# A change to a kernel

A Trainium2 kernel in raw Bass. Each change is traced through the code before it is run; then its result is given, and at the end why.

## The inputs

From the reference program:

~~~python
kernel_name = 'mk_flamingo_gated_d2_seqx_r8_786ae6'
~~~

The reference program's inputs, by name, type and shape:

~~~text
x: float32 [16, 56, 128]
ctx_1024: float32 [16, 1500, 128]
mask_BxS2_ff1: float32 [16, 1500]
mask_BxS2_if1: int32 [16, 1500]
g_xattn: float32 [2]
g_ffn: float32 [2]
L0_xattn_wq: float32 [128, 128]
L0_xattn_wk: float32 [128, 128]
L0_xattn_wv: float32 [128, 128]
L0_xattn_ln_gamma: float32 [128]
L0_xattn_ln_beta: float32 [128]
L0_xattn_dense_w: float32 [128, 128]
L0_xattn_dense_b: float32 [128]
L0_ffn_w_gate: float32 [512, 128]
L0_ffn_w_up: float32 [512, 128]
L0_ffn_w_down: float32 [128, 512]
L1_xattn_W_q: float32 [128, 128]
L1_xattn_b_q: float32 [128]
L1_xattn_W_k: float32 [128, 128]
L1_xattn_b_k: float32 [128]
L1_xattn_W_v: float32 [128, 128]
L1_xattn_b_v: float32 [128]
L1_xattn_W_o: float32 [128, 128]
L1_xattn_b_o: float32 [128]
L1_ffn_gate_w: float32 [8, 128]
L1_ffn_w1: float32 [512, 8, 128]
L1_ffn_b1: float32 [8, 512]
L1_ffn_w2: float32 [128, 8, 512]
L1_ffn_b2: float32 [8, 128]
~~~

## The kernel

This version passes the check below. Parts that the changes do not touch are left out, as marked.

~~~python
from contextlib import ExitStack
import concourse.bass as bass
from concourse import mybir
ALU = mybir.AluOpType
ACT = mybir.ActivationFunctionType
AX = mybir.AxisListType
F32 = mybir.dt.float32
BF16 = mybir.dt.bfloat16
I32 = mybir.dt.int32
B, S, D = 16, 56, 128
S2 = 1500
H, DK = 16, 8
T, TK = 12, 125
GT, NG = 4, 3
NT = B // 2
HALF = 64
ND = B * S // 128
COLS = NT * 128
INNER = 512
FC = INNER // 128
E = 8
HQ = H * S
HQ2 = HQ // 2
CH = HQ // 128
KC = 3
KCW = S2 // KC
PAIRW = 2 * S
PW = 32
NPAIR = H // 2
SLOTS = 2 * NG
KVW = D + H
EPS_LN, EPS_IN = 1e-5, 1e-6
ROUND = 12582912.0
SCALE = 1.0 / float(DK) ** 0.5
KEY_PART = (0, 0, 0, 1, 1, 2)
QUERY_PART = (0, 1, 2, 0, 1, 0)
STACK = len(KEY_PART)
ROWS = 2 * DK
STRIDE = 8
ONES = 0
TWO_ONES = 1.0 + 127 * 2.0 ** -16
KSW = NPAIR * S2 + 128 - TK
MXS = [f"MX{n}" for n in range(CH * KC)]
PLACES = [["MX0", "MX1", "V0"], ["MX2", "MX3", "MX4"], ["DEN", None, "V1"], ["MX5", "MX6", "V2"],
          ["MX7", "WO", "K0"], ["MX8", "MX9", "MX10"], ["MX11", "MX12", "K1"], ["MX13", "MX14", "MX15"],
          ["MX16", "MX17", "K2"], ["MX18", "MX19", "MX20"], [None, None, None], ["SH", None, None]]
ALL = [u for places in PLACES for u in places if u]
ENDS = ["DEN", "WO"]
EARLY = ["K0", "K1", "K2", "V0", "V1", "V2", "K0'", "K1'", "K2'"]
REST_LATER = 3
def kind(unit):
    return "side" if unit[0] in "KV" else "aux"
def units(w, of=None):
    if not isinstance(w, int):
        now = ALL
    elif w < 0:
        now = EARLY + MXS + ["SH"]
    elif w >= B - 1:
        now = ENDS
    else:
        now = [u for u in ALL if not (w == 0 and u in ENDS) and not (w == B - 2 and u[0] == "K")]
    return [u for u in now if of is None or kind(u) == of]
def count_at(w, unit):
    k = kind(unit)
    n = units(w, k).index(unit)
    if isinstance(w, int):
        return 0, n + sum(len(units(j, k)) for j in range(-1, w))
    each = len(units(w, k))
    return each, n + len(units(-1, k)) + len(units(0, k)) - each
def filled(w, unit):
    m, c = count_at(w, unit)
    return c + 1 if m == 0 else w * m + (c + 1)
def bank_of(w, unit):
    return 6 if kind(unit) == "side" else 4 + count_at(w, unit)[1] % 2
def free_of(w, unit):
    return "side_free" if kind(unit) == "side" else f"aux_free{bank_of(w, unit)}"
def emptied(w, unit):
    m, c = count_at(w, unit)
    if kind(unit) == "aux":
        m, c = m // 2, c // 2
    return c + 1 if m == 0 else w * m + (c + 1)
def loads(b, par, n=1):
    return 8 * n * b + (16 - 8 * par) * n
def in_pairs(eng, body, pairs):
    body(0)
    with eng.Fori(1, pairs - 1) as i:
        body(i)
    body(pairs - 1)
def build(nc, xh, ctxT, m0, m1, gates, rows, bq, bk, wkv0, wq0, dense0, wg0, wu0, wd0, wq1, wk1, wv1, wo1,
          gatew, w1, b1, w2, b2, bv, ident_in, hmask_in, hmask1_in, pmask_in,
          den_sel_in, rank_in, out):
    with ExitStack() as ctx:
        def sb(name, shape, dt=F32):
            return ctx.enter_context(nc.sbuf_tensor(name, shape, dt))
        sems = {}
        def sem(name):
            if name not in sems:
                sems[name] = ctx.enter_context(nc.semaphore(name))
            return sems[name]
# ... lines 100 to 102 left out
        att = sb("att", [128, NT, D])
        xT = sb("xT", [128, COLS])
        qT = sb("qT", [128, COLS])
        stats = sb("stats", [128, NT, 6])
# ... lines 107 to 123 left out
        GAMMA, BETA, DENSE_B, B_O = range(4)
# ... lines 125 to 152 left out
        KN = arena[:, 0:3072].rearrange("p (s t d) -> p s t d", s=6, t=GT)
        VN = arena[:, 3072:6216].rearrange("p (s t d) -> p s t d", s=6, t=GT)
        SQ = arena[:, 6216:8264].rearrange("p (s n) -> p s n", s=2)
# ... lines 156 to 174 left out
        KP = [[sb(f"KP{n}_{k}", [128, S2], BF16) for k in range(3)] for n in range(2)]
        krest = kvall[:, :, :].rearrange("p b n -> p (b n)")[:, 0:S2]
        QP = [wgub[:].rearrange("p k n -> p (k n)"), xqb[:].rearrange("p t d -> p (t d)"), xqT[:]]
        QD = [[sb(f"QD{n}_{k}", [128, 2, S], BF16) for k in range(3)] for n in range(2)]
        KSF = [sb("KS0", [128, KSW // 2 + 1])[:], arena[:, 0:KSW // 2 + 1]]
        KS = [k.bitcast(BF16)[:, 0:KSW] for k in KSF]
        two_ones = sb("two_ones", [128, 1])
        QS = [sb(f"QS{n}", [128, HQ], BF16)[:] for n in range(2)]
        Qb = [sb(f"Qb{n}", [128, H, S], BF16) for n in range(2)]
        Vp = [sb(f"Vp{n}", [128, T, NPAIR, PW]) for n in range(2)]
        P = [sb(f"P{n}", [128, HQ]) for n in range(2)]
        mx = sb("mx", [128, CH, KC])
        mneg = sb("mneg", [128, CH], BF16)
        O = sb("O", [128, 2 * PAIRW])
        rden = sb("rden", [128, 2 * PAIRW])
        On = sb("On", [128, 2 * PAIRW])
        gw_sb = sb("gw_sb", [128, E])
        b1_sb = [sb(f"b1_{n}", [128, FC]) for n in range(2)]
        b2_sb = sb("b2_sb", [ND * E, ND, D])
        w1_sb = [wgu[:, n, :] for n in range(2)]
        w2_sb = [silu[:, n, :].rearrange("p (c d) -> p c d", c=FC) for n in range(2)]
        pr = sb("pr", [128, NT, E])
        pc = sb("pc", [128, NT, E])
        ph = sb("ph", [128, NT, E])
# ... lines 199 to 204 left out
        ps = ctx.enter_context(nc.psum_tensor("ps", [128, 8, 512], F32))
        ps2 = ps[:, :, :].rearrange("p b n -> p (b n)")
        def bank4(k):
            return ps2[:, 512 * k:512 * k + 1024].rearrange("p (t d) -> p t d", t=NT)
        mixed = nc.dram_tensor("mixed", (B, H * S, DK), F32, kind="Internal").ap()
        x_flat = nc.dram_tensor("x_flat", (B * S, D), F32, kind="Internal").ap()
        pg_flat = nc.dram_tensor("pg_flat", (B * S, E), F32, kind="Internal").ap()
        block = ctx.enter_context(nc.Block())
        def bc(ap, n, shape):
            return ap.unsqueeze(n).broadcast_to(shape)
        @block.sync
        def _(sp):
# ... lines 217 to 224 left out
            def load_ctx0(b, par, wait):
                if wait:
                    sp.wait_ge(sem("y_ready"), NG * (b - 1))
                sp.dma_start(cT[par][:], ctxT[:, bass.ds(b * S2, S2)]).then_inc(sem(f"ctx0_in{par}"), 16)
            def pair0(i):
                for par in range(2):
                    load_ctx0(2 * i + par, par, not (isinstance(i, int) and i == 0))
            pair0(0)
            with sp.Fori(1, B // 2) as i:
                pair0(i)
            for dst, src in ((dense_sb[:], dense0), (wgu[:, 0, :], wg0), (wgu[:, 1, :], wu0), (wdn[:], wd0),
                             (mi[0:TK, :], m1), (hmask1[:], hmask1_in), (pmask[:], pmask_in),
                             (bv_sb[:], bv), (bq_sb[:], bq), (bk_sb[:], bk), (wq1_sb[:], wq1), (wk1_sb[:], wk1),
                             (wv1_sb[:], wv1), (wo1_sb[:], wo1), (den_sel[:], den_sel_in), (rank[:], rank_in),
                             (gw_sb[:], gatew), (b2_sb[:], b2)):
                sp.dma_start(dst, src).then_inc(sem("late_in"), 16)
            for par in range(2):
# ... lines 242 to 254 left out
            def load_ctx1(w, par):
                sp.wait_ge(sem("side_ready"), filled(w - 1, "V2"))
                sp.dma_start(cT[par][:], ctxT[:, bass.ds((w + 2) * S2, S2)]).then_inc(sem(f"ctx1_in{par}"), 16)
            def spread(rows, j):
                return rows[1 + j:128:STRIDE, :]
# ... lines 260 to 272 left out
            def pair1(i):
                fixed = isinstance(i, int)
                for par in range(2):
                    w = 2 * i + par
                    if not (fixed and w + 2 >= B):
                        load_ctx1(w, par)
                    if not (fixed and w == B - 1):
                        stack(w + 1, 1 - par, fixed and w == 0)
            stack(0, 0, True)
            in_pairs(sp, pair1, B // 2)
            def experts(i):
                for par in range(2):
                    e = 2 * i + par
                    first = isinstance(i, int) and i == 0
                    if not first:
                        sp.wait_ge(sem("h_ready"), 8 * (e - 1))
                    sp.dma_start(w1_sb[par], w1[:, bass.ds(e * INNER, INNER)]).then_inc(sem(f"w1_in{par}"), 16)
                    sp.dma_start(b1_sb[par][:], b1[:, bass.ds(e * FC, FC)]).then_inc(sem(f"b1_in{par}"), 16)
                    if not first:
                        sp.wait_ge(sem("down_ready"), 2 * (e - 1))
                    sp.dma_start(w2_sb[par], w2[:, bass.ds(e * INNER, INNER)]).then_inc(sem(f"w2_in{par}"), 16)
# ... lines 294 to 308 left out
        LATE = 18 * 16
        @block.tensor
        def _(pe):
            def transpose_tiles(src, bank, done):
                for t in range(NT):
                    ins = nc.tensor.transpose(bank4(bank)[:, t, :], src[:, t, :], ident[:])
                    if t % 4 == 3:
                        ins.then_inc(sem(done), 1)
            def project_tiles(lhs, ready, w, bank, done):
                for t in range(NT):
                    if t % 4 == 0:
                        pe.wait_ge(sem(ready), t // 4 + 1)
                    ins = nc.tensor.matmul(bank4(bank)[:, t, :], lhs[:, 128 * t:128 * t + 128], w,
                                           start=True, stop=True)
                ins.then_inc(sem(done), 1)
# ... lines 324 to 326 left out
            pe.wait_ge(sem("setup_in"), 80)
            project_tiles(xT, "xT0_ready", wq0_sb[:], 2, "q0_ps")
            def y_group(b, par, g, first):
                n = NG * b + g
# ... lines 331 to 340 left out
                for t in range(GT):
                    c0 = (GT * g + t) * TK
                    ins = nc.tensor.matmul(ps2[0:TK, 1024 * g + 256 * t:1024 * g + 256 * t + 256],
                                           cT[par][:, c0:c0 + TK], wkv[:].rearrange("p k d -> p (k d)"),
                                           start=True, stop=True)
                ins.then_inc(sem("y_ready"), 1)
            def kv_group(b, par, g, first):
                n = NG * b + g
                if g == 0 and not first:
                    pe.wait_ge(sem("kv_read"), b - 1)
                pe.wait_ge(sem("kp_ready"), n + 1)
                pe.wait_ge(sem("vn_ready"), n + 1)
                pe.wait_ge(sem("emc_ready"), n + 1)
                s6 = NG * par + g
                for t in range(GT):
                    ins = nc.tensor.matmul(ps[:, 6 + par, 0:D + 2], KN[0:TK, s6, t, :], VN[0:TK, s6, t, 0:D + 2],
                                           start=(g == 0 and t == 0), stop=(g == NG - 1 and t == GT - 1))
                ins.then_inc(sem("kv_done"), 1)
# ... lines 359 to 364 left out
            def pair(i):
                first = isinstance(i, int) and i == 0
                last = isinstance(i, int) and i == B // 2 - 1
                for g in range(NG):
                    y_group(2 * i + 1, 1, g, False)
                    kv_group(2 * i, 0, g, first)
                for g in range(NG):
                    if not last:
                        y_group(2 * i + 2, 0, g, False)
                    kv_group(2 * i + 1, 1, g, first)
            in_pairs(pe, pair, B // 2)
            def fill(w, unit, b, par):
                bank = bank_of(w, unit)
                before = emptied(w, unit) - 1
                if not isinstance(before, int) or before > 0:
                    pe.wait_ge(sem(free_of(w, unit)), before)
                if unit[0] == "K":
                    k = int(unit[1])
                    if k == 0:
                        if isinstance(b, int) and b == 0:
                            pe.wait_ge(sem("late_in"), LATE)
                        pe.wait_ge(sem(f"ctx1_in{par}"), loads(b, par))
                    ins = nc.tensor.matmul(ps[:, bank, 0:KCW], wk1_sb[:], cT[par][:, KCW * k:KCW * k + KCW],
                                           start=True, stop=True)
                elif unit[0] == "V":
                    g = int(unit[1])
                    for t in range(GT):
                        c0 = (GT * g + t) * TK
                        ins = nc.tensor.matmul(ps[0:TK, bank, 128 * t:128 * t + 128], cT[par][:, c0:c0 + TK],
                                               wv1_sb[:], start=True, stop=True)
                elif unit[:2] == "MX":
                    c, k = divmod(int(unit[2:]), KC)
                    if c == 0 and k == 0:
                        pe.wait_ge(sem("qb_ready"), b + 1)
                        pe.wait_ge(sem("kp1_ready"), KC * (b + 1))
                    q = Qb[par][:].rearrange("p h s -> p (h s)")
                    ins = nc.tensor.matmul(ps[:, bank, 0:KCW], q[:, 128 * c:128 * c + 128],
                                           KP[par][0][:, KCW * k:KCW * k + KCW], start=True, stop=True)
                elif unit == "SH":
                    pe.wait_ge(sem("mneg_ready"), b + 1)
                    for c in range(CH):
                        for k in range(2):
                            lo, hi = max(128 * c, HQ2 * k), min(128 * c + 128, HQ2 * k + HQ2)
                            if lo < hi:
                                r = ONES + 32 * k
                                ins = nc.tensor.matmul(ps[r:r + 1, bank, lo - HQ2 * k:hi - HQ2 * k],
                                                       mneg[:, c:c + 1], identb[:, lo - 128 * c:hi - 128 * c],
                                                       start=True, stop=True)
                elif unit == "DEN":
                    pe.wait_ge(sem("o_ready"), b + 1)
                    ins = nc.tensor.matmul(ps[:, bank, 0:2 * PAIRW], den_sel[:], O[:], start=True, stop=True)
                else:
                    pe.wait_ge(sem("on_ready"), b + 1)
                    for c in range(2):
                        for k in range(2):
                            lhs = On[:, PAIRW * c + S * k:PAIRW * c + S * k + S]
                            ins = nc.tensor.matmul(ps[HALF * par:HALF * par + S, bank, 0:D], lhs,
                                                   wo1_sb[:, 2 * c + k, :], start=(c + k == 0), stop=(c + k == 2))
                ins.then_inc(sem(kind(unit) + "_ready"), 1)
            pe.wait_ge(sem("kv_read"), B)
            for b in range(B):
                t, r = b // 2, HALF * (b % 2)
                ins = nc.tensor.matmul(ps[r:r + HALF, t // 3, KVW * (t % 3):KVW * (t % 3) + KVW],
                                       qT[:, HALF * b:HALF * b + HALF], kvall[:, b, :], start=True, stop=True)
            ins.then_inc(sem("nd_ready"), 1)
            pe.wait_ge(sem("wabs_ready"), 1)
            nc.tensor.matmul(ps[:, 3, 0:3], onesf[:], wabs[:], start=True, stop=True).then_inc(sem("wsum_ps"), 1)
            pe.wait_ge(sem("kept_ready"), 1)
            nc.tensor.matmul(ps[:, 0, 0:B], onesf[0:TK, :], kept[0:TK, :], start=True,
                             stop=True).then_inc(sem("kept_ps"), 1)
            for unit in EARLY[0:3]:
                fill(-1, unit, 0, 0)
            pe.wait_ge(sem("mix_in"), 32)
            transpose_tiles(att, 4, "attT_ps")
            project_tiles(xT, "attT_ready", dense_sb[:], 1, "dense_ps")
            for unit in EARLY[3:6]:
                fill(-1, unit, 0, 0)
            pe.wait_ge(sem("xq_ready"), 1)
            for t in range(NT):
                ins = nc.tensor.transpose(ps[:, 4, :].bitcast(BF16)[:, 128 * t:128 * t + 128], xqb[:, t, :], identb[:])
            ins.then_inc(sem("xqT_ps"), 1)
            pe.wait_ge(sem("side_free"), emptied(-1, "V2"))
            fill(-1, EARLY[6], 1, 1)
            pe.wait_ge(sem("xqT_ready"), 1)
            pe.wait_ge(sem("wq_ready"), 1)
            for t in range(NT):
                for k in range(2):
                    if t >= 2:
                        pe.wait_ge(sem("hid_ready"), t - 1)
                    ins = nc.tensor.matmul(ps[:, 2 * k + t % 2, :], xqT[:, 128 * t:128 * t + 128], wgub[:, k, :],
                                           start=True, stop=True)
                ins.then_inc(sem("gu_ps"), 1)
            fill(-1, EARLY[7], 1, 1)
            for t in range(NT):
                pe.wait_ge(sem("hq_ready"), t + 1)
                if t >= 2:
                    pe.wait_ge(sem("hqT_ready"), t - 1)
                for c in range(FC):
                    ins = nc.tensor.transpose(ps[:, 4 + t % 2, :].bitcast(BF16)[:, 128 * c:128 * c + 128],
                                              hqb[:, t, 128 * c:128 * c + 128], identb[:])
                ins.then_inc(sem("hqT_ps"), 1)
            for t in range(NT):
                pe.wait_ge(sem("hqT_ready"), t + 1)
                for c in range(FC):
                    ins = nc.tensor.matmul(bank4(0)[:, t, :], hqT[:, t, c, :], wdnb[:, c, :],
                                           start=(c == 0), stop=(c == FC - 1), skip_group_check=True)
            ins.then_inc(sem("ffn_ps"), 1)
            fill(-1, EARLY[8], 1, 1)
            pe.wait_ge(sem("ln_done"), 2)
            transpose_tiles(xn, 0, "xT1_ps")
            for k in range(2):
                pe.wait_ge(sem("xT1_ready"), k + 1)
                ins = nc.tensor.matmul(ps[:, 2 + k, :], wq1_sb[:], xT[:, 512 * k:512 * k + 512], start=True,
                                       stop=True).then_inc(sem("q1_ps"), 1)
            def scores(b, par, t, k, first):
                n = b * T + t
                if t == 0 and k == 0:
                    pe.wait_ge(sem(f"stacked{par}"), loads(b, par, 2 * STACK))
                    pe.wait_ge(sem(free_of(b - 1, "SH")), emptied(b - 1, "SH"))
                if k == 0 and not (first and t < 2):
                    pe.wait_ge(sem("p_ready"), n - 1)
                for p in range(4 * k, 4 * k + 4):
                    c0 = S2 * p + TK * t
                    ins = nc.tensor.matmul(ps[:, 2 * (t % 2) + k, PAIRW * (p % 4):PAIRW * (p % 4) + PAIRW],
                                           KS[par][:, c0:c0 + 128], QS[par][:, PAIRW * p:PAIRW * p + PAIRW],
                                           start=True, stop=True)
                if k == 1:
                    ins.then_inc(sem("sc_ready"), 1)
            def weigh(b, par, t, first):
                n = b * T + t
                pe.wait_ge(sem("p_ready"), n + 1)
                if t == 0 and not (first and par == 0):
                    pe.wait_ge(sem("o_ready"), b)
                for p in range(NPAIR):
                    r, c = PW * (p % 4), PAIRW * (p // 4)
                    ins = nc.tensor.matmul(ps[r:r + PW, 7, c:c + PAIRW], Vp[par][0:TK, t, p, :],
                                           P[t % 2][0:TK, PAIRW * p:PAIRW * p + PAIRW],
                                           start=(t == 0 and p < 4), stop=(t == T - 1), skip_group_check=True)
                ins.then_inc(sem("pv_done"), 1)
            def window(w, par, first_pair):
                def unit_at(t, place):
                    unit = PLACES[t][place]
                    if unit in units(w):
                        b = w - 1 if unit in ENDS else w + 2 if unit[0] == "K" else w + 1
                        fill(w, unit, b, par if unit[0] == "K" else 1 - par)
                first = first_pair and par == 0
                for t in range(T):
                    scores(w, par, t, 0, first)
                    unit_at(t, 0)
                    scores(w, par, t, 1, first)
                    unit_at(t, 1)
                    if t > 0:
                        weigh(w, par, t - 1, first_pair)
                    elif not first:
                        weigh(w - 1, 1 - par, T - 1, first_pair)
                    unit_at(t, 2)
            pe.wait_ge(sem("filled"), 1)
            for unit in MXS + ["SH"]:
                fill(-1, unit, 0, 0)
            def pair1(i):
                fixed = isinstance(i, int)
                for par in range(2):
                    window(2 * i + par, par, fixed and i == 0)
            in_pairs(pe, pair1, B // 2)
            weigh(B - 1, 1, T - 1, False)
            fill(B, "DEN", B - 1, 1)
            fill(B, "WO", B - 1, 1)
            pe.wait_ge(sem("ln_done"), 3)
            transpose_tiles(xn, 0, "xT2_ps")
            for t in range(NT):
                if t % 4 == 0:
                    pe.wait_ge(sem("xT2_ready"), t // 4 + 1)
                ins = nc.tensor.matmul(ps[:, 6, E * t:E * t + E], xT[:, 128 * t:128 * t + 128], gw_sb[:],
                                       start=True, stop=True)
            ins.then_inc(sem("logit_ps"), 1)
            def up(e, par, first):
                pe.wait_ge(sem(f"w1_in{par}"), loads(e, par))
                xv = xT[:].rearrange("p (b q) -> p b q", q=HALF)
                for c in range(FC):
                    for k in range(2):
                        u = 2 * c + k
                        if not (first and u < 4):
                            pe.wait_ge(sem("h_ready"), 8 * e + u - 3)
                        nc.tensor.matmul(ps[:, u % 4, 0:8 * S], w1_sb[par][:, 128 * c:128 * c + 128],
                                         xv[:, 8 * k:8 * k + 8, 0:S], start=True, stop=True).then_inc(sem("up_ps"), 1)
            def down(e, par, first):
                pe.wait_ge(sem(f"w2_in{par}"), loads(e, par))
                pe.wait_ge(sem("h_ready"), 8 * e + 8)
                for k in range(2):
                    if not first:
                        pe.wait_ge(sem("moe_done"), 2 * e + k - 3)
                    for t in range(min(4, ND - 4 * k)):
                        for c in range(FC):
                            lhs = hT[:, par, c, 512 * k + 128 * t:512 * k + 128 * t + 128]
                            ins = nc.tensor.matmul(ps[:, 4 + 2 * par + k, 128 * t:128 * t + 128], lhs,
                                                   w2_sb[par][:, c, :], start=(c == 0), stop=(c == FC - 1),
                                                   skip_group_check=True)
                    ins.then_inc(sem("down_ready"), 1)
            def second_biases():
                pe.wait_ge(sem("pgd_in"), 16)
                pe.wait_ge(sem("pg_ready"), 1)
                nc.tensor.transpose(ps[0:ND * E, 7, 0:128], pgd[:].rearrange("p t e -> p (t e)"),
                                    ident[:]).then_inc(sem("pgT_ps"), 1)
                pe.wait_ge(sem("pgT_ready"), 1)
                for k in range(2):
                    ins = nc.tensor.matmul(ps[:, 6 + k, 0:128 * min(4, ND - 4 * k)], pgT[:], b2_sb[:, 4 * k:min(ND, 4 * k + 4), :],
                                           start=True, stop=True)
                ins.then_inc(sem("b2_ps"), 1)
            up(0, 0, True)
            def pair2(i):
                fixed = isinstance(i, int)
                first, last = fixed and i == 0, fixed and i == E // 2 - 1
                up(2 * i + 1, 1, False)
                if first:
                    second_biases()
                down(2 * i, 0, first)
                if not last:
                    up(2 * i + 2, 0, False)
                if first:
                    pe.wait_ge(sem("b2_done"), 1)
                down(2 * i + 1, 1, first)
            in_pairs(pe, pair2, E // 2)
        @block.scalar
        def _(act):
            def ln_std(n, eps):
                act.wait_ge(sem("ln_var"), n)
                nc.scalar.activation(sd[:], mv[:, :, 1], ACT.Sqrt, bias=eps[:]).then_inc(sem("ln_std"), 1)
            def copy_halves(dst, bank, done, ready):
                for k in range(2):
                    act.wait_ge(sem(done), k + 1)
                    nc.scalar.copy(dst[:, 512 * k:512 * k + 512], ps[:, bank + k, :]).then_inc(sem(ready), 1)
            def fill_ones(n):
                nc.scalar.copy(KSF[n], two_ones[:].broadcast_to([128, KSW // 2 + 1])).then_inc(sem(f"ks{n}_ready"), 1)
            act.wait_ge(sem("setup_done"), 1)
            fill_ones(0)
            ln_std(1, eps_ln)
            copy_halves(xT, 0, "xT0_ps", "xT0_ready")
            ln_std(2, eps_in)
            copy_halves(qT, 4, "q0T_ps", "q0T_ready")
            def square(b, par, g, first_pair):
                n, k = NG * b + g, NG * par + g
                act.wait_ge(sem("y_ready"), n + 1)
                if not (first_pair and k < 2):
                    act.wait_ge(sem("ss_ready"), n - 1)
                nc.scalar.activation(SQ[0:TK, k % 2, :], ps2[0:TK, 1024 * g:1024 * g + 1024], ACT.Square,
                                     scale=float(D) ** -0.5).then_inc(sem("sq_ready"), 1)
            def deviation(n, k):
                act.wait_ge(sem("ss_ready"), n + 1)
                nc.scalar.activation(sdk[0:TK, k % 2, :], ss[0:TK, k % 2, :], ACT.Sqrt,
                                     bias=eps_in[0:TK, :]).then_inc(sem("sdk_ready"), 1)
            def values(n, k):
                act.wait_ge(sem("kn_ready"), n + 1)
                act.wait_ge(sem("emc_ready"), n + 1)
                for t in range(GT):
                    c0 = 1024 * (k % NG) + 256 * t + D
                    ins = nc.scalar.activation(VN[0:TK, k, t, 0:D], ps2[0:TK, c0:c0 + D], ACT.Copy,
                                               scale=VN[0:TK, k, t, D + 2:D + 3])
                ins.then_inc(sem("vn_ready"), 1)
            def pair(i):
                first = isinstance(i, int) and i == 0
                for par in range(2):
                    for g in range(NG):
                        k = NG * par + g
                        n = NG * (2 * i + par) + g
                        square(2 * i + par, par, g, first)
                        if not (first and k < 1):
                            values(n - 1, (k - 1) % SLOTS)
                        deviation(n, k)
            in_pairs(act, pair, B // 2)
            values(NG * B - 1, SLOTS - 1)
            act.wait_ge(sem("setup_in"), 80)
            nc.scalar.activation(th[:], gate_sb[:], ACT.Tanh).then_inc(sem("th_ready"), 1)
            def values1(w, g, b, par):
                act.wait_ge(sem("side_ready"), filled(w, f"V{g}"))
                if g == 0 and not (isinstance(b, int) and b < 2):
                    act.wait_ge(sem("pv_done"), T * (b - 1))
                nc.scalar.copy(Vp[par][0:TK, GT * g:GT * g + GT, :, 1:1 + 2 * DK],
                               ps[0:TK, bank_of(w, f"V{g}"), :].rearrange("p (t j d) -> p t j d", t=GT, j=NPAIR)
                               ).then_inc(sem("side_free"), 1)
            def key_part1(w, unit, b, par):
                k = int(unit[1])
                act.wait_ge(sem("side_ready"), filled(w, unit))
                nc.scalar.activation(KP[par][0][:, KCW * k:KCW * k + KCW], ps[:, bank_of(w, unit), 0:KCW],
                                     ACT.Identity, bias=bk_sb[:]).then_inc(sem("kp1_ready"), 1)
            def key_part2(w, prime, b, par):
                act.wait_ge(sem("side_free"), emptied(w, "K2" + prime))
                nc.scalar.copy(KP[par][1][:], krest).then_inc(sem("kp2_ready"), 1)
            act.wait_ge(sem("filled"), 1)
            for unit in EARLY[0:3]:
                key_part1(-1, unit, 0, 0)
            key_part2(-1, "", 0, 0)
            copy_halves(xT, 4, "attT_ps", "attT_ready")
            values1(-1, 0, 0, 0)
            ln_std(3, eps_in)
            values1(-1, 1, 0, 0)
            values1(-1, 2, 0, 0)
            ln_std(4, eps_ln)
            act.wait_ge(sem("xqT_ps"), 1)
            nc.scalar.copy(xqT[:], ps[:, 4, :].bitcast(BF16)).then_inc(sem("xqT_ready"), 1)
            key_part1(-1, EARLY[6], 1, 1)
            act.wait_ge(sem("cgu_ready"), 1)
            for t in range(NT):
                act.wait_ge(sem("gu_ps"), t + 1)
                if t >= 2:
                    act.wait_ge(sem("hid_ready"), t - 1)
                nc.scalar.activation(silu[:, t % 2, :], ps[:, t % 2, :], ACT.Silu,
                                     scale=cg[:, t:t + 1]).then_inc(sem("silu_ready"), 1)
            key_part1(-1, EARLY[7], 1, 1)
            for t in range(NT):
                act.wait_ge(sem("hqT_ps"), t + 1)
                nc.scalar.copy(hqT[:, t, :, :].rearrange("p c n -> p (c n)"),
                               ps[:, 4 + t % 2, :].bitcast(BF16)[:, 0:INNER]).then_inc(sem("hqT_ready"), 1)
            key_part1(-1, EARLY[8], 1, 1)
            ln_std(5, eps_ln)
            copy_halves(xT, 0, "xT1_ps", "xT1_ready")
            for k in range(2):
                act.wait_ge(sem("q1_ps"), k + 1)
                nc.scalar.activation(qT[:, 512 * k:512 * k + 512], ps[:, 2 + k, :], ACT.Identity,
                                     bias=bq_sb[:]).then_inc(sem("q1T_ready"), 1)
            key_part2(-1, "'", 1, 1)
            act.wait_ge(sem("hqT_ps"), NT)
            act.wait_ge(sem("hq_ready"), NT)
            fill_ones(1)
            def exponentials(b, par, t, first):
                n = b * T + t
                act.wait_ge(sem("sc_ready"), n + 1)
                if not (first and t < 2):
                    act.wait_ge(sem("pv_done"), n - 1)
                act.wait_ge(sem("kb_ready"), 1)
                src = ps[0:TK, 2 * (t % 2):2 * (t % 2) + 2, 0:HQ2]
                nc.scalar.activation(P[t % 2][0:TK, :].rearrange("p (k n) -> p k n", k=2), src, ACT.Exp,
                                     scale=kscale[0:TK, bass.ds(n, 1)],
                                     bias=kbias[0:TK, bass.ds(n, 1)]).then_inc(sem("p_ready"), 1)
            def take_sums(b):
                act.wait_ge(sem("pv_done"), T * (b + 1))
                if not (isinstance(b, int) and b == 0):
                    act.wait_ge(sem("on_ready"), b)
                nc.scalar.copy(O[:], ps[:, 7, 0:2 * PAIRW]).then_inc(sem("o_ready"), 1)
            def pair1(i):
                fixed = isinstance(i, int)
                for par in range(2):
                    w = 2 * i + par
                    has = units(w)
                    for t in range(T):
                        exponentials(w, par, t, fixed and w == 0)
                        if t == 0 and "DEN" in has:
                            take_sums(w - 1)
                        unit = PLACES[t][2]
                        if t == 10 and "K2" in has:
                            key_part2(w, "", w + 2, par)
                        elif unit not in has:
                            continue
                        elif unit[0] == "V":
                            values1(w, int(unit[1]), w + 1, 1 - par)
                        elif unit[0] == "K":
                            key_part1(w, unit, w + 2, par)
            in_pairs(act, pair1, B // 2)
            take_sums(B - 1)
            ln_std(6, eps_ln)
            copy_halves(xT, 0, "xT2_ps", "xT2_ready")
            act.wait_ge(sem("logit_ready"), 1)
            nc.scalar.activation(pr[:], pr[:], ACT.Exp).then_inc(sem("pexp_ready"), 1)
            def inner(e, par, first_pair):
                act.wait_ge(sem(f"b1_in{par}"), loads(e, par))
                for u in range(8):
                    c, k = divmod(u, 2)
                    act.wait_ge(sem("up_ps"), 8 * e + u + 1)
                    if u == 0 and not first_pair:
                        act.wait_ge(sem("down_ready"), 2 * (e - 1))
                    nc.scalar.activation(hT[:, par, c, 8 * S * k:8 * S * k + 8 * S], ps[:, u % 4, 0:8 * S],
                                         ACT.Gelu_apprx_tanh,
                                         bias=b1_sb[par][:, c:c + 1]).then_inc(sem("h_ready"), 1)
            def pair2(i):
                for par in range(2):
                    inner(2 * i + par, par, isinstance(i, int) and i == 0)
            in_pairs(act, pair2, E // 2)
        @block.gpsimd
        def _(pool):
            for n in range(2):
                nc.gpsimd.memset(Vp[n][:], 0.0)
            for n in range(2):
                ins = nc.gpsimd.memset(QS[n], 0.0)
            ins.then_inc(sem("zeroed"), 1)
            pool.wait_ge(sem("zeroed"), 1)
            for n in range(2):
                ins = nc.gpsimd.memset(Vp[n][:, :, :, 0:1], 1.0)
            ins.then_inc(sem("filled"), 1)
            def keys(b, par, g, first):
                n, k = NG * b + g, NG * par + g
                pool.wait_ge(sem("kv_done"), n + 1)
                pool.wait_ge(sem("rk_ready"), n + 1)
                nc.gpsimd.tensor_tensor(VN[0:TK, k, :, D:D + 3], emcat[0:TK, bass.ds(b * T + GT * g, GT), :],
                                        rk[0:TK, k % 2, :, 1:4], ALU.mult).then_inc(sem("emc_ready"), 1)
                pool.wait_ge(sem("kn_ready"), n + 1)
                kn = KN[0:TK, k, :, :]
                nc.gpsimd.tensor_tensor(kn, kn, bc(row[0:TK, GAMMA, :], 1, [TK, GT, D]),
                                        ALU.mult).then_inc(sem("kg_ready"), 1)
                pool.wait_ge(sem("kg_ready"), n + 1)
                nc.gpsimd.tensor_tensor(kn, kn, bc(row[0:TK, BETA, :], 1, [TK, GT, D]),
                                        ALU.add).then_inc(sem("kb0_ready"), 1)
            def pair(i):
                for par in range(2):
                    for g in range(NG):
                        keys(2 * i + par, par, g, isinstance(i, int) and i == 0)
            in_pairs(pool, pair, B // 2)
            def key_part3(b, par):
                pool.wait_ge(sem("kp2_ready"), b + 1)
                nc.gpsimd.tensor_tensor(KP[par][2][:], krest, KP[par][1][:], ALU.subtract).then_inc(sem("kp3_ready"), 1)
            def queries(b, par, first_pair):
                if not first_pair:
                    pool.wait_ge(sem("aux_ready"), filled(b - 3, MXS[-1]))
                    pool.wait_ge(sem(f"stacked{par}"), loads(b - 2, par, 2 * STACK))
                nc.gpsimd.tensor_tensor(Qb[par][:], bc(QP[0][:, bass.ds(b * HALF, S)], 1, [128, H, S]),
                                        bc(hmask1[:], 2, [128, H, S]), ALU.mult).then_inc(sem("qb_ready"), 1)
                pool.wait_ge(sem("qp_ready"), 1)
                for k in range(3):
                    ins = nc.gpsimd.tensor_tensor(QD[par][k][:], bc(QP[k][:, bass.ds(b * HALF, S)], 1, [128, 2, S]),
                                                  bc(pmask[:], 2, [128, 2, S]), ALU.mult)
                ins.then_inc(sem("q_ready"), 1)
            key_part3(0, 0)
            pool.wait_ge(sem("qp1_ready"), 1)
            for b in range(2):
                queries(b, b, True)
            key_part3(1, 1)
            def pair1(i):
                for par in range(2):
                    b = 2 * i + par + 2
                    queries(b, par, False)
                    key_part3(b, par)
            pair1(0)
            with pool.Fori(1, B // 2 - 1) as i:
                pair1(i)
        @block.vector
        def _(dve):
            v = nc.vector
            steps = [0]
            def step(ins):
                steps[0] += 1
                ins.then_inc(sem("dve_step"), 1)
                dve.wait_ge(sem("dve_step"), steps[0])
            def layernorm(n, src, dst, signal=None):
                for t in range(NT):
                    ins = v.bn_stats(stats[:, t, :], src[:, t, :])
                step(ins)
                for t in range(NT):
                    ins = v.bn_aggr(mv[:, t, :], stats[:, t, :])
                ins.then_inc(sem("ln_var"), 1)
                dve.wait_ge(sem("ln_std"), n)
                step(v.reciprocal(rstd[:], sd[:]))
                for t in range(NT):
                    ins = v.tensor_scalar(dst[:, t, :], src[:, t, :], mv[:, t, 0:1], rstd[:, t:t + 1],
                                          ALU.subtract, ALU.mult)
                if signal:
                    ins.then_inc(sem(signal), 1)
                else:
                    step(ins)
            def rows_of(k):
                return bc(row[:, k, :], 1, [128, NT, D])
            v.memset(onesf[:], 1.0)
            v.memset(eps_ln[:], EPS_LN)
            v.memset(eps_in[:], EPS_IN)
            v.memset(two_ones[:], TWO_ONES)
            v.memset(att[:], 0.0).then_inc(sem("setup_done"), 1)
            dve.wait_ge(sem("x_in"), 32)
            layernorm(1, x, xn, "ln_done")
            step(v.tensor_copy(identb[:], ident[:]))
            dve.wait_ge(sem("wkv_in"), 16)
            step(v.tensor_reduce(wkv_mean[:], wkv[:], AX.X, ALU.add, negate=True))
            step(v.tensor_scalar(wkv_mean[:], wkv_mean[:], 1.0 / D, None, ALU.mult))
            for k in range(2):
                ins = v.tensor_scalar(wkv[:, k, :], wkv[:, k, :], wkv_mean[:, k:k + 1], None, ALU.add)
            ins.then_inc(sem("wkv_ready"), 1)
            dve.wait_ge(sem("setup_in"), 80)
            step(v.tensor_tensor(em2[0:TK, :], em[0:TK, :], em[0:TK, :], ALU.mult))
            v.tensor_copy(emcat[0:TK, :, 0], em2[0:TK, :])
            v.tensor_copy(emcat[0:TK, :, 2], em2[0:TK, :])
            v.memset(rk[:], 1.0)
            v.tensor_copy(emcat[0:TK, :, 1], em[0:TK, :]).then_inc(sem("em_ready"), 1)
            hm3 = bc(hmask[:], 2, [128, H, DK])
            v.tensor_tensor(gmask[:].rearrange("p (h d) -> p h d", h=H),
                            row[:, GAMMA, :].rearrange("p (h d) -> p h d", h=H), hm3, ALU.mult)
            step(v.tensor_tensor(bmask[:].rearrange("p (h d) -> p h d", h=H),
                                 row[:, BETA, :].rearrange("p (h d) -> p h d", h=H), hm3, ALU.mult))
            dve.wait_ge(sem("q0_ps"), 1)
            layernorm(2, bank4(2), t0)
            step(v.tensor_tensor(t0[:], t0[:], rows_of(GAMMA), ALU.mult))
            step(v.tensor_tensor(t0[:], t0[:], rows_of(BETA), ALU.add))
            v.tensor_scalar(t0[:], t0[:], 0.0, EPS_IN, ALU.max, ALU.add).then_inc(sem("q0_ready"), 1)
            def norms(n, k):
                dve.wait_ge(sem("sq_ready"), n + 1)
                v.tensor_reduce(ss[0:TK, k % 2, :], SQ[0:TK, k % 2, :].rearrange("p (j d) -> p j d", d=D),
                                AX.X, ALU.add).then_inc(sem("ss_ready"), 1)
            def keys(b, n, k, first_pair):
                g = k % NG
                dve.wait_ge(sem("sdk_ready"), n + 1)
                if not (first_pair and k < 2):
                    dve.wait_ge(sem("emc_ready"), n - 1)
                r = rk[0:TK, k % 2, :, :]
                v.reciprocal(r[:, :, 0:4:3], sdk[0:TK, k % 2, :].rearrange("p (t j) -> p t j", j=2)
                             ).then_inc(sem("rk_ready"), 1)
                dve.wait_ge(sem("rk_ready"), n + 1)
# ... lines 866 to 869 left out
            def relu(n, k):
                dve.wait_ge(sem("kb0_ready"), n + 1)
                kn = KN[0:TK, k, :, :]
                v.tensor_scalar(kn, kn, 0.0, EPS_IN, ALU.max, ALU.add).then_inc(sem("kp_ready"), 1)
            def state(b, par):
                dve.wait_ge(sem("kv_done"), NG * (b + 1) + SLOTS)
                kv = ps[:, 6 + par, :]
                v.tensor_tensor(kvtmp[:, par, :], kv[:, 0:D], gmask[:], ALU.mult).then_inc(sem("kvt_ready"), 1)
                v.tensor_tensor(kvall[:, bass.ds(b, 1), D:KVW], hmask[:].unsqueeze(1),
                                bc(kv[:, D + 1:D + 2], 1, [128, 1, H]), ALU.mult)
                dve.wait_ge(sem("kvt_ready"), b + 1)
                v.scalar_tensor_tensor(kvall[:, bass.ds(b, 1), 0:D], bmask[:].unsqueeze(1), kv[:, D:D + 1],
                                       kvtmp[:, par, :].unsqueeze(1), ALU.mult, ALU.add).then_inc(sem("kv_read"), 1)
            def pair(i):
                first = isinstance(i, int) and i == 0
                for par in range(2):
                    b = 2 * i + par
                    for g in range(NG):
                        n, k = NG * b + g, NG * par + g
                        norms(n, k)
                        if not (first and k < 2):
                            relu(n - 2, (k - 2) % SLOTS)
                        if g == 0 and not first:
                            state(b - 2, par)
                        keys(b, n, k, first)
# ... lines 895 to 901 left out
            def nd(t):
                return ps[:, t // 3, KVW * (t % 3):KVW * (t % 3) + KVW]
# ... lines 904 to 912 left out
            def key_rest(w, unit, b, par):
                k = int(unit[1])
                dve.wait_ge(sem("kp1_ready"), KC * b + k + 1)
                if k == 0 and not (isinstance(b, int) and b == 0):
                    dve.wait_ge(sem("kp3_ready"), b)
                cols = slice(KCW * k, KCW * k + KCW)
                v.scalar_tensor_tensor(krest[:, cols], ps[:, bank_of(w, unit), 0:KCW], bk_sb[:], KP[par][0][:, cols],
                                       ALU.add, ALU.subtract).then_inc(sem("side_free"), 1)
# ... lines 921 to 967 left out
            def steps_of():
                step(v.tensor_scalar(amax[:], amax[:], 1e-5, None, ALU.max))
                step(v.reciprocal(qs[:], amax[:]))
                v.tensor_scalar(qs[:], qs[:], 127.0, None, ALU.mult)
                step(v.tensor_scalar(amax[:], amax[:], 1.0 / 127.0, None, ALU.mult))
# ... lines 973 to 1019 left out
            def empty(w, unit, b, par):
                bank = bank_of(w, unit)
                dve.wait_ge(sem("aux_ready"), filled(w, unit))
                if unit[:2] == "MX":
                    c, k = divmod(int(unit[2:]), KC)
                    if c == 0 and k == 0 and not (isinstance(b, int) and b == 0):
                        dve.wait_ge(sem("mneg_ready"), b)
                    ins = v.tensor_reduce(mx[:, c, k:k + 1], ps[:, bank, 0:KCW], AX.X, ALU.max)
                elif unit == "SH":
                    if not (isinstance(b, int) and b < 2):
                        dve.wait_ge(sem("sc_ready"), T * (b - 1))
                    for k in range(2):
# ... lines 1032 to 1046 left out
            def maxima(w):
                for unit in MXS[-2:]:
                    dve.wait_ge(sem(free_of(w, unit)), emptied(w, unit))
                v.tensor_reduce(mneg[:], mx[:], AX.X, ALU.max, negate=True).then_inc(sem("mneg_ready"), 1)
# ... lines 1051 to 1069 left out
            def pair1(i):
                for par in range(2):
                    window(2 * i + par, par)
            in_pairs(dve, pair1, B // 2)
            def residual(tiles):
                step(v.scalar_tensor_tensor(x[:, tiles, :], att[:, tiles, :], th[:, 1:2], x[:, tiles, :],
                                            ALU.mult, ALU.add))
                for t in range(tiles.start, tiles.stop):
                    ins = v.bn_stats(stats[:, t, :], x[:, t, :])
                step(ins)
                for t in range(tiles.start, tiles.stop):
                    ins = v.bn_aggr(mv[:, t, :], stats[:, t, :])
                return ins
# ... lines 1083 to 1094 left out
            ins.then_inc(sem("ln_done"), 1)
            dve.wait_ge(sem("logit_ps"), 1)
            lg = ps[:, 6, 0:NT * E].rearrange("p (t e) -> p t e", e=E)
            full3 = [128, NT, E]
            step(v.tensor_reduce(pm[:], lg, AX.X, ALU.max))
            v.tensor_tensor(pr[:], lg, bc(pm[:], 2, full3), ALU.subtract).then_inc(sem("logit_ready"), 1)
            dve.wait_ge(sem("pexp_ready"), 1)
            step(v.tensor_reduce(pd[:], pr[:], AX.X, ALU.add))
            step(v.reciprocal(pd[:], pd[:]))
            step(v.tensor_tensor(pr[:], pr[:], bc(pd[:], 2, full3), ALU.mult))
            step(v.tensor_copy(pc[:], pr[:]))
            for k in range(2):
                step(v.tensor_reduce(pm[:], pc[:], AX.X, ALU.max))
# ... lines 1108 to 1114 left out
            step(v.tensor_tensor(pg[:], pg[:], ph[:], ALU.add))
            step(v.tensor_tensor(pg[:], pg[:], pr[:], ALU.mult))
            v.tensor_scalar(pg[:], pg[:], th[:, 3:4], None, ALU.mult).then_inc(sem("pg_ready"), 1)
            dve.wait_ge(sem("pgT_ps"), 1)
# ... lines 1119 to 1123 left out
            def add_expert(e, par, first_pair):
                for k in range(2):
                    dve.wait_ge(sem("down_ready"), 2 * e + k + 1)
                    if first_pair and par == 0:
                        dve.wait_ge(sem("b2_done"), 1)
                    else:
                        dve.wait_ge(sem("moe_done"), 2 * e + k - 1)
                    for t in range(min(4, ND - 4 * k)):
                        ins = v.scalar_tensor_tensor(xd[:, 4 * k + t, :], ps[:, 4 + 2 * par + k, 128 * t:128 * t + 128],
                                                     pgd[:, 4 * k + t, bass.ds(e, 1)], xd[:, 4 * k + t, :],
                                                     ALU.mult, ALU.add)
                    ins.then_inc(sem("moe_done"), 1)
            def pair2(i):
                for par in range(2):
                    add_expert(2 * i + par, par, isinstance(i, int) and i == 0)
            in_pairs(dve, pair2, E // 2)
def _layout(v):
# ... lines 1141 to 1146 left out
    def rep(a):
        return np.broadcast_to(a, (128,) + a.shape)
# ... lines 1149 to 1195 left out
def kernel(**inputs):
    import numpy as np
    import concourse.bacc as bacc
    from concourse.bass_utils import run_bass_kernel_spmd
    laid = {n: np.ascontiguousarray(a) for n, a in _layout({k: np.asarray(a) for k, a in inputs.items()}).items()}
    nc = bacc.Bacc("TRN2", target_bir_lowering=False, num_devices=1)
    args = {n: nc.dram_tensor(n + "_dram", a.shape, mybir.dt.from_np(a.dtype), kind="ExternalInput").ap()
            for n, a in laid.items()}
    out = nc.dram_tensor("out_dram", (B, S, D), F32, kind="ExternalOutput").ap()
    build(nc, out=out, **args)
    r = run_bass_kernel_spmd(nc, [{n + "_dram": a for n, a in laid.items()}], core_ids=[0])
    return r.results[0]["out_dram"]
~~~

## The check

Each version is built for the chip and then run in the instruction-level simulator with its race detector on. The run must end, and the outputs must be finite and agree with the reference within bounds. A version can fail by a data race, a semaphore race, a deadlock, NaN or inf, wrong values, a read of memory that it has not written, or a refusal by the build. The simulator fills memory that was never written with NaN and refuses most reads of bytes that still belong to an earlier tile. The race detector takes semaphore waits and drains, with what follows from them, as order. Queue order serves between TensorE's matmuls and transposes, except in the row-tile case below; on another engine it does not order a compute instruction's write after an earlier compute instruction's read, whatever the distance. It also counts as data races, when nothing orders them, two engines on one PSUM bank and 32-partition quadrant, reads included; two matmuls from different row tiles of one tiling mode into one bank and quadrant; and two Pool instructions in which different Q7 cores both read or both write the same 16 partitions, the cores being counted from each operand's start partition. A wait on an engine's compute instruction covers its earlier compute instructions. Most reads of SBUF or PSUM bytes last written under another tensor's name are refused, padding included.

## Change 1, to the kernel above

~~~diff
--- before.py
+++ after.py
@@ -531,12 +531,12 @@
             fill(B, "WO", B - 1, 1)
             pe.wait_ge(sem("ln_done"), 3)
             transpose_tiles(xn, 0, "xT2_ps")
-            for t in range(NT):
-                if t % 4 == 0:
-                    pe.wait_ge(sem("xT2_ready"), t // 4 + 1)
-                ins = nc.tensor.matmul(ps[:, 6, E * t:E * t + E], xT[:, 128 * t:128 * t + 128], gw_sb[:],
-                                       start=True, stop=True)
-            ins.then_inc(sem("logit_ps"), 1)
+            pe.wait_ge(sem("xT2_ready"), 2)
+            def logits():
+                for t in range(NT):
+                    ins = nc.tensor.matmul(ps[:, 6, E * t:E * t + E], xT[:, 128 * t:128 * t + 128], gw_sb[:],
+                                           start=True, stop=True)
+                ins.then_inc(sem("logit_ps"), 1)
             def up(e, par, first):
                 pe.wait_ge(sem(f"w1_in{par}"), loads(e, par))
                 xv = xT[:].rearrange("p (b q) -> p b q", q=HALF)
@@ -571,13 +571,14 @@
                                            start=True, stop=True)
                 ins.then_inc(sem("b2_ps"), 1)
             up(0, 0, True)
+            logits()
             def pair2(i):
                 fixed = isinstance(i, int)
                 first, last = fixed and i == 0, fixed and i == E // 2 - 1
                 up(2 * i + 1, 1, False)
+                down(2 * i, 0, first)
                 if first:
                     second_biases()
-                down(2 * i, 0, first)
                 if not last:
                     up(2 * i + 2, 0, False)
                 if first:
~~~

### Trace

1. The hunks, in order.
 - Hunk 1, waits: the two-stage wait on `xT2_ready` (1 at t=0, 2 at t=4) becomes one wait for 2, placed before `up` is defined.
 - Hunk 1, matmuls: the router matmuls (xT, gw_sb, PSUM bank 6 columns 0 to 63, increment of `logit_ps`) move into a function `logits()`.
 - Hunk 2, first part: `logits()` is called after `up(0, 0, True)`, which writes banks 0 to 3, increments `up_ps` and waits on `w1_in0` and `h_ready`.
 - Hunk 2, second part: `second_biases()` (banks 7 and 6, waits on `pgd_in`, `pg_ready` and `pgT_ready`, increments of `pgT_ps` and `b2_ps`) moves behind `down(0, 0, True)`, which writes banks 4 and 5.

2. Can the wait `xT2_ready` >= 2 be met? ScalarE runs `copy_halves(xT, 0, "xT2_ps", "xT2_ready")`, k = 0 and 1, one increment each, total 2. Its waits are `xT2_ps` >= 1 and 2, and `transpose_tiles(xn, 0, "xT2_ps")` increments at t=3 and t=7, both queued on the PE ahead of the new wait. The wait is met. It also covers every column of xT before `up` or `logits` reads it.

3. Banks 0 and 1 in `up(0,0)`: the last reader is the ScalarE copy of the xT2 transposes. The wait for 2 follows both copies, so the write of banks 0 and 1 is ordered after the reads.

4. Banks 2 and 3 in `up(0,0)`: the last readers are the exponentials of the last window. For the final tile, t=11, `weigh(B - 1, 1, T - 1, False)` waits `p_ready` >= 15*12+12 = 192, the last exponential. That wait sits earlier in the PE queue. The write of banks 2 and 3 is therefore ordered too.

5. Does `up(0, 0, True)` run to its end before `logits()`? FC = 512 // 128 = 4, so u = 2c + k runs 0 to 7.
 - u = 0..3: `if not (first and u < 4)` is false, so no wait. Banks 0, 1, 2, 3 are written and `up_ps` reaches 4.
 - u = 4: the condition is true, and the PE waits `h_ready` >= 8*0 + 4 - 3 = 1.
 - u = 7: the wait would be `h_ready` >= 4.
 So the PE cannot pass u = 4 until one increment of `h_ready` has come.

6. Who raises `h_ready`? The printed source is the Gelu activation in ScalarE's `inner`, ending `.then_inc(sem("h_ready"), 1)`. The scalar block is printed whole. After `copy_halves(xT, 0, "xT2_ps", "xT2_ready")` its order is:
 - `act.wait_ge(sem("logit_ready"), 1)`
 - the Exp on pr, incrementing `pexp_ready`
 - `in_pairs(act, pair2, E // 2)`, whose first body is `inner(0, 0, True)`.
 ScalarE waits on the sequencer in program order, so `inner(0)` cannot issue while `logit_ready` is 0.

7. Who raises `logit_ready`? VectorE does: `v.tensor_tensor(pr[:], lg, ..., ALU.subtract).then_inc(sem("logit_ready"), 1)`. Ahead of it stands `dve.wait_ge(sem("logit_ps"), 1)`, and lg is bank 6, so the wait is a true dependence.

8. Who raises `logit_ps`? Only the last matmul of `logits()`. In the new text that call stands after `up(0, 0, True)` in the PE stream. The cycle is:
 - PE at u = 4 waits for `h_ready` 1, value 0.
 - ScalarE waits for `logit_ready` 1, value 0.
 - VectorE waits for `logit_ps` 1, value 0.
 - The increment of `logit_ps` lies behind the PE's own wait.
 Could the PE's reorder window bring the logit matmuls forward? The Trainium skill's TensorE page allows only LDWEIGHTS to be pulled ahead; MATMULs stay in program order, and the blocked `wait_ge` precedes them. The cycle stays closed.

9. Was the earlier order free of this cycle? There the logit matmuls and `logit_ps` came before `up(0,0)`. VectorE and then ScalarE went on, and the u = 4 wait was met by `inner(0)` at its u = 0, which needs only `up_ps` >= 1 and b1. The fault comes from the moved call alone.

10. Could SyncE break or precede the cycle? `experts(0)` has `first` true, so e = 0 loads w1, b1 and w2 without waits, and e = 1 has no wait either. If those loads lie behind something unseen, `w1_in0` would block the PE even earlier, which is still no progress. SyncE supplies no `logit_ps` or `h_ready` in the printed lines.

11. `second_biases()` after `down(0, 0, True)`: `down(0)` waits `w2_in0` and `h_ready` >= 8, and writes banks 4 and 5, for which `first` skips the `moe_done` waits. `add_expert(0)` waits for `b2_done`, but `down(0)` waits for nothing that VectorE raises from `b2_done` on; through ScalarE's `inner(0)` it needs only the earlier `logit_ready`. By itself this move makes no cycle in the printed lines. The transpose goes to bank 7 and the biases to banks 6 and 7. `pg_ready` comes after the softmax, so bank 6's logits have been read by then. `down(1)` writes banks 6 and 7 only after `b2_done` >= 1. The place of the `pgd_in` transfer in the SyncE stream is left out, so nothing rests on it.

12. Does any race come before the stop? The new overlap is up's first four matmuls ahead of the logits. Both only read xT, and banks 0 to 3 were closed in steps 3 and 4. Bank 6 is not touched before the stop. Nothing printed raises a race first.

13. Weighing: the stall of step 8 depends on no timing. The PE stops at u = 4 of the first expert with ScalarE and VectorE each waiting on the next. The forecast is a deadlock on every schedule, ahead of any comparison of values.

Verdict before the run: it deadlocks (chance of passing: 2 in 100).

### Result

The version deadlocked.

~~~text
DeadlockException: Deadlock detected!
simulate(): machine quiescent with 53 timeline(s) still parked — deadlock:
  core 0 I-280: parked on SemWait { wait: SyncWait { sync_type: semaphore, id: 129, ant_name: Some("pg_ready"), wait_mode: sem_ge_imm, wait_value: Some(1), wait_reg: None }, receive_overhead_ns: 0 }
  core 0 I-2836: parked on SemWait { wait: SyncWait { sync_type: semaphore, id: 132, ant_name: Some("h_ready"), wait_mode: sem_ge_imm, wait_value: Some(1), wait_reg: None }, receive_overhead_ns: 29 }
  core 0 I-4145: parked on SemWait { wait: SyncWait { sync_type: semaphore, id: 202, ant_name: Some("logit_ready"), wait_mode: sem_ge_imm, wait_value: Some(1), wait_reg: None }, receive_overhead_ns: 8 }
[cut]
~~~

## Trying a fix

Steps 5 to 8 found this fault. The message's h_ready 1 is the PE's wait at u = 4 and logit_ready 1 is ScalarE's; pg_ready 1 lies downstream. The repair must raise logit_ps before that u = 4 wait, keeping the first four up matmuls ahead.

~~~diff
--- before.py
+++ after.py
@@ -544,4 +544,6 @@
                     for k in range(2):
                         u = 2 * c + k
+                        if first and u == 4:
+                            logits()
                         if not (first and u < 4):
                             pe.wait_ge(sem("h_ready"), 8 * e + u - 3)
@@ -572,5 +574,4 @@
                 ins.then_inc(sem("b2_ps"), 1)
             up(0, 0, True)
-            logits()
             def pair2(i):
                 fixed = isinstance(i, int)
~~~

Only up(0, 0, True) has first true, so logit_ps rises once, before the wait for h_ready 1. VectorE and ScalarE can then reach inner(0). Banks 0 to 3 and bank 6 stay disjoint, and no count changes. The remaining risk is second_biases behind down(0), which the stall hid: its banks 6 and 7 are written after pg_ready, while down(0) uses 4 and 5. The left-out SyncE order likely allows this. Chance of passing: 91 in 100.

The patched version passed the check.

The run confirms that the cycle is gone and that `second_biases()` behind `down(0, 0, True)` passes; the patched version was not run on a chip. It cures the fault but gives up part of the overlap: four of the eight `up(0, 0, True)` matmuls now follow the logits. "The repair must raise logit_ps before that u = 4 wait" is too strong: ScalarE's stream was another place to mend. "The left-out SyncE order likely allows this" was a guess.

## Why change 1 failed

Each engine meets its waits in stream order, so a result must not be queued behind a wait that depends on it. This comes from the code. The old order protected these lines: the logit matmuls stood ahead of `up(0, 0, True)`. The Trainium skill's TensorE page lets only LDWEIGHTS be pulled ahead of in-flight MATMULs, so a chip would hang too (not run).

The trace in hindsight. Step 8 decided it, on the waits set out in steps 5 to 7, and these steps hold. The recount agrees: FC = 4 gives u = 0 to 7, the first wait is at u = 4, and step 4's 192 is right. VectorE's wait on `logit_ps` is read from the code. Step 11's question over `second_biases()` behind `down(0, 0, True)` is settled for the simulator, since the patched version keeps that order. Step 10 set aside the unseen SyncE lines and rested nothing on them.

To carry over. When a producer's instructions are moved behind a block that itself waits on another engine, follow that engine's stream in order and check that it does not first wait, even through a third engine, for the moved result.
